# A change to a kernel

A Trainium2 kernel in raw Bass. Each change is traced through the code before it is run; then its result is given, and at the end why.

## The inputs

From the reference program:

~~~python
kernel_name = 'mk_xattn_ffn_d1_seqx_r2_2a6144'
~~~

The reference program's inputs, by name, type and shape:

~~~text
x: float32 [1, 4096, 512]
ctx_1024: float32 [1, 3202, 512]
L0_xattn_Wk: float32 [512, 512]
L0_xattn_Wv: float32 [512, 512]
L0_xattn_bv: float32 [512]
L0_xattn_Wq: float32 [512, 512]
L0_xattn_bq: float32 [512]
L0_xattn_Wo: float32 [512, 512]
L0_xattn_bo: float32 [512]
L0_ffn_w_router: float32 [512, 16]
L0_ffn_w_fc: float32 [16, 512, 256]
L0_ffn_w_gate: float32 [16, 512, 256]
L0_ffn_w_proj: float32 [16, 256, 512]
~~~

## The kernel

This version passes the check below. Parts that the changes do not touch are left out, as marked.

~~~python
from contextlib import ExitStack
import concourse.bass as bass
from concourse import mybir
ALU = mybir.AluOpType
ACT = mybir.ActivationFunctionType
AX_X = mybir.AxisListType.X
F32, F16, BF16, I32 = mybir.dt.float32, mybir.dt.float16, mybir.dt.bfloat16, mybir.dt.int32
P = 128
EPS = 1e-5
XN_S = 2.0 ** 10
W_S = 2.0 ** 10
CTX_S = 2.0 ** 7
Q_S = 2.0 ** 7
# ... lines 14 to 16 left out
def three_passes(pe, out, stationary, moving, first, last):
    s_hi, s_lo = stationary
    m_hi, m_lo = moving
    pe.matmul(out, s_hi, m_hi, start=first, stop=False)
    pe.matmul(out, s_hi, m_lo, start=False, stop=False)
    return pe.matmul(out, s_lo, m_hi, start=False, stop=last)
def build(nc, x, ctx_in, Wk, Wv, bv, Wq, bq, Wo, bo, w_router, w_fc, w_gate, w_proj, out):
    _, T, D = x.shape
    S = ctx_in.shape[1]
    E, _, H = w_fc.shape
    KT = D // P
    NT = T // P
    G4 = 4
    NG = NT // G4
    NK = S // P
    TAIL = S - NK * P
    CAP = 2 * T // E
    SM = float(D) ** -0.5
# ... lines 35 to 39 left out
    x1_dram = nc.dram_tensor("x1_dram", [NT, P, D], F32, kind="Internal").ap()
    rows_dram = nc.dram_tensor("rows_dram", [T, 2 * D], F16, kind="Internal").ap()
    TW = 16
    tbl_dram = nc.dram_tensor("tbl_dram", [2 * E * CAP, TW], F32, kind="Internal").ap()
    eo_dram = nc.dram_tensor("eo_dram", [E * CAP, D], F32, kind="Internal").ap()
    with ExitStack() as whole:
        def sem(name):
            return whole.enter_context(nc.semaphore(name))
        def sb(name, shape, dt, ctx=whole):
            return ctx.enter_context(nc.sbuf_tensor(name, shape, dt))
        ident = sb("ident", [P, P], F32)
        nhalf = sb("nhalf", [P, 1], F32)
        eps_c = sb("eps_c", [P, 1], F32)
        bo_row = sb("bo_row", [P, D], F32)
# ... lines 54 to 56 left out
        SE = sb("SE", [P, NT], F32)
        OH2 = sb("OH2", [P, NT, E], BF16)
# ... lines 59 to 65 stand in the diff
            attend(nc, locals())
        experts(nc, locals())
    return nc
def setup(nc, v):
    sb, sem = v["sb"], v["sem"]
    x_t, ctx2, q_dram, tbl_dram, TW = (v[n] for n in ("x_t", "ctx2", "q_dram", "tbl_dram", "TW"))
    Wk, Wv, bv, Wq, bq, Wo, bo = (v[n] for n in ("Wk", "Wv", "bv", "Wq", "bq", "Wo", "bo"))
    D, S, KT, NT, G4, NG, NK, TAIL, E, CAP = (v[n] for n in ("D", "S", "KT", "NT", "G4", "NG", "NK", "TAIL", "E", "CAP"))
    ident, nhalf, eps_c, bo_row, s_const = (v[n] for n in ("ident", "nhalf", "eps_c", "bo_row", "s_const"))
# ... lines 75 to 88 stand in the diff
        bq_c = sb("bq_c", [P, KT], F32, c)
        bv_c = sb("bv_c", [P, KT], F32, c)
        bo_1 = sb("bo_1", [1, D], F32, c)
# ... lines 92 to 95 left out
        mv = sb("mv", [P, 2], F32, c)
        var_e = sb("var_e", [P, 1], F32, c)
        rstd = sb("rstd", [P, 1], F32, c)
        ZW = E * CAP * TW // P // 4
        zrow = sb("zrow", [P, ZW], F32, c)
        tail_f = sb("tail_f", [TAIL, D], F32, c)
        tail_hi = sb("tail_hi", [TAIL, D], F16, c)
        tail_lo = sb("tail_lo", [TAIL, D], F16, c)
        bank = [c.enter_context(nc.psum_tensor(f"bank{i}", [P, 512], F32)) for i in range(8)]
        s_w = [sem(f"s_w{i}") for i in range(4)]
        s_b = sem("s_b")
        s_x = [sem(f"s_x{i}") for i in range(G4)]
        s_c = [sem(f"s_c{i}") for i in range(3)]
        s_tail = sem("s_tail")
        s_zero = sem("s_zero")
        s_zr = sem("s_zr")
        mv_ready = sem("mv_ready")
# ... lines 113 to 124 stand in the diff
        mm_pe = sem("mm_pe")
        mm_hi = sem("mm_hi")
# ... lines 127 to 133 left out
        wo_pe = sem("wo_pe")
# ... lines 135 to 144 left out
        with nc.Block() as block:
            @block.sync
            def _(sp):
                def load_x(n, k):
                    sp.dma_start(x_raw[:, k, :], x_t[n, :, :]).then_inc(s_x[k], 16)
                def load_c(n, j):
                    sp.dma_start(c_raw[:, j, :], ctx2[bass.ds(n * P, P), :]).then_inc(s_c[j], 16)
                sp.dma_start(w_b[:], Wo.rearrange("(k p) d -> p k d", p=P)).then_inc(s_w[0], 16)
                sp.dma_start(w_a[:], Wv.rearrange("(k p) d -> p k d", p=P)).then_inc(s_w[1], 16)
# ... lines 154 to 187 stand in the diff
            def _(pool):
                pool.memset(ident[:], 0.0).then_inc(s_const, 1)
# ... lines 190 to 194 left out
                pool.affine_select(out=ident[:], in_=ident[:], compare_op=ALU.not_equal, fill=1.0, base=0,
                                   pattern=[[-1, P]], channel_multiplier=1).then_inc(s_const, 1)
                def deviation(n):
                    pool.wait_ge(mv_ready, n + 1)
                    pool.tensor_tensor(var_e[:], mv[:, 1:2], eps_c[:], ALU.add).then_inc(ve_ready, 1)
                    pool.wait_ge(ve_ready, n + 1)
                    pool.tensor_tensor(rstd[:], var_e[:], nhalf[:], ALU.pow).then_inc(rstd_ready, 1)
                def q_low(g, k):
# ... lines 203 to 219 stand in the diff
                act.dma_start(bv_c[:], bv.rearrange("(k p) -> p k", p=P), allow_slow_non_contiguous=True).then_inc(s_b, 16)
                act.dma_start(bo_1[:], bo.rearrange("(a d) -> a d", a=1)).then_inc(s_b, 16)
                act.dma_start(tail_f[:], ctx2[NK * P:S, :]).then_inc(s_tail, 16)
# ... lines 223 to 225 left out
                    act.dma_start(tbl_dram[h * n_zero:(h + 1) * n_zero].rearrange("(p r) c -> p (r c)", p=P),
                                  zrow[:]).then_inc(s_zero, 16)
# ... lines 228 to 247 stand in the diff
                        act.wait_ge(q_lo, G4 * g + k - 1)
                    act.activation(q_f[:, k % 2], bank[4 + k % 2][:], ACT.Identity, bias=qb[:, k:k + 1],
                                   scale=Q_S / (XN_S * W_S)).then_inc(q_f_ready, 1)
# ... lines 251 to 266 stand in the diff
                act.wait_ge(tail_step, 2)
# ... lines 268 to 289 stand in the diff
                act.wait_ge(bo_done, 1)
            @block.vector
            def _(dve):
                def stats(n, k, s_load):
                    dve.wait_ge(s_x[k], s_load)
                    dve.bn_stats(st6[:], x_raw[:, k, :])
                    dve.drain()
# ... lines 297 to 322 stand in the diff
                    dve.tensor_copy(q_st[:, k % 2, :, 0, :],
                                    q_f[:, k % 2].rearrange("p (j c) -> p j c", c=P)).then_inc(q_hi, 1)
                def product_low(u, out, hi, n_hi):
                    dve.wait_ge(mm_hi, n_hi)
                    dve.scalar_tensor_tensor(out=out, in0=bank[4 + u % 2][:], scalar=W_S, in1=hi,
                                             op0=ALU.mult, op1=ALU.subtract).then_inc(mm_free, 1)
# ... lines 329 to 411 stand in the diff
                    times_g(bank[6 + j % 2][:], P, n * P, v_pe)
                def weight_product(u, a, b, first):
                    wait_for(pe, mm_free, first + u - 1)
                    for t in range(KT):
                        last = pe.matmul(bank[4 + u % 2][:], a[:, t, u * P:(u + 1) * P], b[:, t, :],
                                         start=(t == 0), stop=(t == KT - 1))
                    last.then_inc(mm_pe, 1)
                pe.wait_ge(s_const, 5)
                pe.wait_ge(s_w[0], 16)
                for u in range(KT):
                    if u >= 2:
                        pe.wait_ge(wo_sb, u - 1)
                    for t in range(KT):
                        last = pe.transpose(bank[2 + u % 2][:, t * P:(t + 1) * P], w_b[:, t, u * P:(u + 1) * P], ident[:])
                    last.then_inc(wo_pe, 1)
                pe.wait_ge(s_w[1], 16)
# ... lines 428 to 435 stand in the diff
                    pe.matmul(bank[6][:], bv_b[:, t, :], woT[:, t, :], start=(t == 0), stop=False)
                pe.matmul(bank[6][:], ones[0:1, :], bo_1[:], start=False, stop=True).then_inc(bo_pe, 1)
                pe.wait_ge(s_tail, 16)
                for t in range(KT):
                    last = pe.transpose(bank[3][:, t * TAIL:(t + 1) * TAIL], tail_f[:, t * P:(t + 1) * P],
                                        ident[0:TAIL, 0:TAIL])
                last.then_inc(kt_pe, 1)
                pe.wait_ge(s_w[2], 16)
                pe.wait_ge(s_w[3], 16)
                for u in range(KT):
                    weight_product(u, w_b, w_c, KT)
                for u in range(KT):
                    for t in range(KT):
                        last = pe.matmul(bank[7][:, u:u + 1], w_c[:, t, u * P:(u + 1) * P], bq_c[:, t:t + 1],
                                         start=(t == 0), stop=(t == KT - 1))
                last.then_inc(qb_pe, 1)
                pe.wait_ge(mm_free, 2 * KT)
                pe.wait_ge(bo_done, 1)
# ... lines 454 to 476 stand in the diff
def attend(nc, v):
    sb, sem = v["sb"], v["sem"]
    x_t, q_dram, x1_dram, rows_dram, w_router = (v[n] for n in ("x_t", "q_dram", "x1_dram", "rows_dram", "w_router"))
    tbl_dram, TW = v["tbl_dram"], v["TW"]
    D, S, KT, NT, NK, TAIL, E, CAP, SM = (v[n] for n in ("D", "S", "KT", "NT", "NK", "TAIL", "E", "CAP", "SM"))
    ident, nhalf, eps_c, bo_row = (v[n] for n in ("ident", "nhalf", "eps_c", "bo_row"))
    kT, vv, v_tail = v["kT"], v["vv"], v["v_tail"]
    R12, PP, M12, SE, OH2, tot1 = (v[n] for n in ("R12", "PP", "M12", "SE", "OH2", "tot1"))
    NCH = -(-S // 512)
    width = [min(512, S - 512 * c) for c in range(NCH)]
    SKIP = float(1 << 20)
    with ExitStack() as c_:
        def buf(name, shape, dt):
            return sb(name, shape, dt, c_)
        qt = buf("qt", [P, KT, 2 * P], F16)
        s_sb = buf("s_sb", [P, S], F32)
        p_sb = buf("p_sb", [P, S], F32)
        p_hl = buf("p_hl", [P, 2, NK * P], F16)
# ... lines 495 to 504 left out
        x_in = buf("x_in", [P, D], F32)
# ... lines 506 to 511 left out
        mv = buf("mvb", [P, 2], F32)
        var_e = buf("var_eb", [P, 1], F32)
        rstd = buf("rstdb", [P, 1], F32)
# ... lines 515 to 525 left out
        before = buf("before", [P, P], BF16)
# ... lines 527 to 540 left out
        ps_t = c_.enter_context(nc.psum_tensor("ps_t", [P, 512], F32))
        ps_m = c_.enter_context(nc.psum_tensor("ps_m", [P, 512], F32))
# ... lines 543 to 578 left out
        with nc.Block() as block:
            @block.sync
            def _(sp):
                def load_q(t):
                    sp.dma_start(qt[:], q_dram[bass.ds(t, 1)].rearrange("a k p c -> p (a k) c")).then_inc(q_in, 16)
                def load_x(t):
                    sp.dma_start(x_in[:], x_t[bass.ds(t, 1)].rearrange("a p c -> p (a c)")).then_inc(x_ld, 16)
# ... lines 586 to 605 left out
                def step(t, post, more):
                    transpose_p(t, True)
                    if post:
                        store_x1(t - 1)
                        store_rows(t - 1)
                    if more:
                        sp.wait_ge(sc_pe, NCH * (t + 2))
                        load_q(t + 2)
# ... lines 614 to 625 left out
            def _(pool):
# ... lines 627 to 644 left out
                def deviation(t):
                    pool.wait_ge(mv_rdy, t + 1)
                    pool.tensor_tensor(var_e[:], mv[:, 1:2], eps_c[:], ALU.add).then_inc(ve_rdy, 1)
                    pool.wait_ge(ve_rdy, t + 1)
                    pool.tensor_tensor(rstd[:], var_e[:], nhalf[:], ALU.pow).then_inc(rs_rdy, 1)
                def scatter(t):
# ... lines 651 to 657 left out
                    for k in range(2):
                        pool.indirect_dma_start(tbl_dram, bass.IndirectOffsetOnAxis(ap=idx[:, k:k + 1], axis=0),
                                                tok[:], None, bounds_check=2 * E * CAP - 1,
                                                oob_is_err=False).then_inc(scat, 16)
                def step(t):
                    deviation(t - 1)
                    add_bias(t)
                    scatter(t - 1)
# ... lines 666 to 696 left out
                def step(t, post, more):
                    if post:
                        rows_high(t - 1)
                        xT_copy(t - 1)
                    if more:
                        exponentials(t + 1)
                    if post:
                        router_sum(t - 1)
# ... lines 705 to 715 left out
            def _(dve):
# ... lines 717 to 756 left out
                def normed(t):
                    dve.wait_ge(rs_rdy, t + 1)
                    dve.tensor_scalar(xs2[:], x1[:], mv[:, 0:1], rstd[:], ALU.subtract, ALU.mult).then_inc(xs_rdy, 1)
# ... lines 760 to 802 left out
                def step(t, post, more):
                    if post:
                        residual(t - 1)
                    inverse(t)
                    for c in range(NCH if more else 0):
                        evacuate(t + 1, c)
                        if c == 2:
                            if post:
                                normed(t - 1)
                                rows_low(t - 1)
                            tail_in(t)
                    if not more:
                        normed(t - 1)
                        rows_low(t - 1)
                        tail_in(t)
                    if more:
                        bias(t + 1)
                    if post:
                        route(t - 1)
                    if more:
                        low(t + 1)
                    if post:
                        place(t - 1)
# ... lines 826 to 832 left out
                with dve.Fori(2, NT - 1) as t:
# ... lines 834 to 836 left out
                normed(NT - 1)
# ... lines 838 to 843 left out
            def _(pe):
                def scores(t, c):
                    if c == 0:
                        pe.wait_ge(q_in, 16 * (t + 1))
                    wait_for(pe, sc_ev, NCH * t if c < 3 else NCH * t + c - 2)
                    for k in range(KT):
# ... lines 850 to 856 stand in the diff
                    wait_for(pe, tl_rdy, t)
                    pe.transpose(ps_l[0:3 * TAIL, 0:P], tail3[:].rearrange("p a k -> p (a k)"), ident[:]).then_inc(tl_pe, 1)
                def times_values(t, post):
                    wait_for(pe, x1_rdy, t)
                    pe.wait_ge(pT_in, 32 * (t + 1))
                    for k in range(NK):
                        three_passes(pe, acc[:], (pT[:, 0, k, :], pT[:, 1, k, :]), (vv[:, k, 0, :], vv[:, k, 1, :]),
                                     k == 0, False)
                        if post and k == NK // 2:
# ... lines 866 to 868 left out
                def xT_pe_(t):
                    pe.wait_ge(xs_rdy, t + 1)
                    for k in range(KT):
                        last = pe.transpose(ps_t[:, k * P:(k + 1) * P], xs2[:, k * P:(k + 1) * P], ident[:])
                    last.then_inc(xT_pe2, 1)
                def logits(t):
                    pe.wait_ge(xT_ev, t + 1)
                    wait_for(pe, idx_rdy, t)
                    for k in range(KT):
                        last = pe.matmul(ps_m[:, 0:E], xT2[:, k, :], w_r[:, k, :], start=(k == 0), stop=(k == KT - 1))
                    last.then_inc(lg_pe, 1)
# ... lines 880 to 884 left out
                def step(t, post, more):
                    for c in range(NCH if more else 0):
                        scores(t + 1, c)
                        if c == 1:
                            tail_T(t)
                        if c == 4 and post:
                            xT_pe_(t - 1)
                    if not more:
                        tail_T(t)
                        xT_pe_(t - 1)
                    if post:
                        logits(t - 1)
                    times_values(t, post)
# ... lines 898 to 911 left out
def experts(nc, v):
    sb, sem = v["sb"], v["sem"]
    w_fc, w_gate, w_proj, out_t = (v[n] for n in ("w_fc", "w_gate", "w_proj", "out_t"))
    x1_dram, rows_dram, eo_dram = (v[n] for n in ("x1_dram", "rows_dram", "eo_dram"))
    tbl_dram, TW, T, ident = v["tbl_dram"], v["TW"], v["T"], v["ident"]
    D, KT, NT, E, CAP, H = (v[n] for n in ("D", "KT", "NT", "E", "CAP", "H"))
    R12, PP, M12, SE, OH2, tot1 = (v[n] for n in ("R12", "PP", "M12", "SE", "OH2", "tot1"))
    J = CAP // P
    HT = H // P
    XT = NT // E
    SETS, PER = 4, 2
    with ExitStack() as c_:
# ... lines 924 to 939 left out
        rows = buf("rows", [P, J * 2 * D], F16)
        xT = buf("xTe", [P, 2, J, 2, KT, P], F16)
# ... lines 942 to 944 left out
        wg = buf("wg", [P, 2, KT, 2, H], F16)
        wf = buf("wf", [P, 2, KT, 2, H], F16)
        wp = buf("wp", [P, 2, HT, 2, D], F16)
        th = buf("th", [P, HT, CAP], F32)
        hf = buf("hf", [P, HT, CAP], F32)
        hT = buf("hT", [P, 2, HT, 2, CAP], F16)
        o_sb = buf("o_sb", [P, J, D], F32)
        cidx = buf("cidx", [P, NT, 2], I32)
        cw = buf("cw", [P, SETS, PER * 2], F32)
        got = buf("got", [P, SETS, PER * 2, D], F32)
        pg = [c_.enter_context(nc.psum_tensor(f"pg{i}", [P, 512], F32)) for i in range(4)]
        po = [c_.enter_context(nc.psum_tensor(f"po{i}", [P, 512], F32)) for i in range(4)]
# ... lines 957 to 960 left out
        crow_rdy = sem("crow_rdy")
        pe2 = sem("pe2")
        d_rdy = sem("d_rdy")
        x1_in = sem("x1_in")
        gf_rdy = sem("gf_rdy")
        g_in = sem("g_in")
# ... lines 967 to 972 stand in the diff
        h_rdy = sem("h_rdy")
        o_pe, o_ev = sem("o_pe"), sem("o_ev")
        o_out = [sem(f"o_out{i}") for i in range(J)]
# ... lines 976 to 978 left out
        with nc.Block() as block:
            @block.sync
            def _(sp):
                def load_gf(e):
                    sp.dma_start(raw_g[:], w_gate[bass.ds(e, 1)].rearrange("a (k p) h -> p (a k) h", p=P)).then_inc(wg_in, 16)
                    sp.dma_start(raw_f[:], w_fc[bass.ds(e, 1)].rearrange("a (k p) h -> p (a k) h", p=P)).then_inc(wf_in, 16)
                def load_p(e):
                    sp.dma_start(raw_p[:], w_proj[bass.ds(e, 1)].rearrange("a (k p) d -> p (a k) d", p=P)).then_inc(wp_in, 16)
                def store(e, j):
                    sp.wait_ge(o_ev, J * e + j + 1)
                    sp.dma_start(eo_dram[bass.ds(CAP * e + P * j, P), :], o_sb[:, j, :]).then_inc(o_out[j], 16)
# ... lines 990 to 994 left out
                def load_x1(first):
                    sp.dma_start(x1s[:, bass.ds(first, XT), :],
                                 x1_dram[bass.ds(first, XT)].rearrange("n p d -> p n d")).then_inc(x1_in, 16)
                def transpose_rows(b):
                    sp.dma_start_transpose(xT[:, b].rearrange("p j h k c -> p (j h k) c"), rows[:]).then_inc(x_in, 16)
                def step(e, b, before, more_gf, more_p):
                    if more_gf:
                        sp.wait_ge(wgl, 2 * (e + 2))
                        load_gf(e + 2)
                    elif more_p:
                        sp.wait_ge(u_pe, 4 * e)
                    if more_p:
                        sp.wait_ge(g_in, 16 * J * (e + 2))
                    load_x1(XT * e)
                    if more_p:
                        transpose_rows(1 - b)
                    if before:
                        for j in range(J):
                            store(e - 1, j)
# ... lines 1014 to 1021 stand in the diff
                step(1, 1, True, True, True)
                with sp.Fori(1, E // 2 - 1) as m:
# ... lines 1024 to 1027 left out
                for j in range(J):
                    store(E - 1, j)
                with sp.Fori(0, NT // PER) as n:
                    sp.wait_ge(c_use, n + 1)
                    sp.dma_start(out_t[bass.ds(PER * n, PER)].rearrange("n p d -> p n d"),
                                 x1s[:, bass.ds(PER * n, PER), :]).then_inc(y_out, 16)
                sp.wait_ge(y_out, 16 * (NT // PER))
            @block.gpsimd
            def _(pool):
# ... lines 1037 to 1043 stand in the diff
                                                bounds_check=T - 1, oob_is_err=False).then_inc(g_in, 16)
                def collect(n):
                    wait_for(pool, c_use, n - SETS + 1)
                    for j in range(PER):
                        for k in range(2):
                            pool.indirect_dma_start(got[:, n % SETS, 2 * j + k, :], None, eo_dram,
                                                    bass.IndirectOffsetOnAxis(ap=cidx[:, PER * n + j, k:k + 1], axis=0),
                                                    bounds_check=E * CAP - 1, oob_is_err=False).then_inc(c_in[n % SETS], 16)
# ... lines 1052 to 1055 left out
                for j in range(J):
# ... lines 1057 to 1060 left out
            def _(act):
                def gf_high(e, b):
                    wait_for(act, u_pe, 4 * (e - 1))
                    act.wait_ge(wg_in, 16 * (e + 1))
                    act.activation(wg[:, b, :, 0, :], raw_g[:], ACT.Copy, scale=W_S).then_inc(wgh, 1)
                    act.wait_ge(wf_in, 16 * (e + 1))
                    act.activation(wf[:, b, :, 0, :], raw_f[:], ACT.Copy, scale=W_S).then_inc(wgh, 1)
                def p_high(e, b):
                    wait_for(act, o_pe, J * (e - 1))
                    act.wait_ge(wp_in, 16 * (e + 1))
                    act.activation(wp[:, b, :, 0, :], raw_p[:], ACT.Copy, scale=W_S).then_inc(wph, 1)
                def gate_tanh(e, h):
                    act.wait_ge(u_pe, 4 * e + 2 * h + 1)
                    wait_for(act, h_rdy, 2 * e)
                    act.activation(th[:, h, :], pg[2 * h][:], ACT.Tanh, scale=0.5 / (XN_S * W_S)).then_inc(th_rdy, 1)
                def out_rows(e, j):
                    act.wait_ge(o_pe, J * e + j + 1)
                    wait_for(act, o_out[j], 16 * e)
                    act.activation(o_sb[:, j, :], po[j][:], ACT.Copy, scale=1.0 / (H_S * W_S)).then_inc(o_ev, 1)
# ... lines 1080 to 1082 left out
                def step(e, b, down, more):
                    if more:
                        gf_high(e + 1, 1 - b)
                    gate_tanh(e, 0)
                    gate_tanh(e, 1)
                    p_high(e, b)
                    if down:
                        for j in range(J):
                            out_rows(e - 1, j)
# ... lines 1092 to 1100 left out
                act.wait_ge(o_ev, J * E)
            @block.vector
            def _(dve):
                def gf_low(e, b):
                    for raw, w, n in ((raw_g, wg, 1), (raw_f, wf, 2)):
                        dve.wait_ge(wgh, 2 * e + n)
                        dve.scalar_tensor_tensor(out=w[:, b, :, 1, :], in0=raw[:], scalar=W_S, in1=w[:, b, :, 0, :],
                                                 op0=ALU.mult, op1=ALU.subtract).then_inc(wgl, 1)
# ... lines 1109 to 1136 left out
                dve.tensor_tensor(tmp2[:, :, 0], M12[:, :, 1], M12[:, :, 0], ALU.subtract).then_inc(d_rdy, 1)
# ... lines 1138 to 1156 left out
                def step(e, b, more):
                    if more:
                        gf_low(e + 1, 1 - b)
                    hidden(e, 0, b)
                    hidden(e, 1, b)
                    p_low(e, b)
# ... lines 1163 to 1170 left out
                with dve.Fori(0, NT // (PER * SETS)) as m:
                    for i in range(SETS):
                        n = SETS * m + i
                        dve.tensor_copy(cw[:, i, :], pw[:, bass.ds(PER * n, PER), :].rearrange("p n k -> p (n k)"))
                        dve.drain()
                        dve.wait_ge(c_in[i], 2 * PER * 16 * (m + 1))
                        for q in range(2):
                            for j in range(PER):
                                y = x1s[:, bass.ds(PER * n + j, 1), :].rearrange("p a d -> p (a d)")
                                last = dve.scalar_tensor_tensor(out=y, in0=got[:, i, 2 * j + q, :],
                                                                scalar=cw[:, i, 2 * j + q:2 * j + q + 1], in1=y,
                                                                op0=ALU.mult, op1=ALU.add)
                            if q == 0:
                                dve.drain()
                        last.then_inc(c_use, 1)
            @block.tensor
            def _(pe):
# ... lines 1188 to 1194 stand in the diff
                        last = three_passes(pe, pg[u][:].rearrange("p (j c) -> p j c", c=P),
                                            (w[:, b, k, 0, h * P:(h + 1) * P], w[:, b, k, 1, h * P:(h + 1) * P]),
                                            (xT[:, b, :, 0, k, :], xT[:, b, :, 1, k, :]), k == 0, k == KT - 1)
                    last.then_inc(u_pe, 1)
                def down(e, j, b):
# ... lines 1200 to 1202 left out
                    wait_for(pe, o_ev, J * (e - 1) + j + 1)
                    for k in range(HT):
                        last = three_passes(pe, po[j][:],
                                            (hT[:, b, k, 0, j * P:(j + 1) * P], hT[:, b, k, 1, j * P:(j + 1) * P]),
                                            (wp[:, b, k, 0, :], wp[:, b, k, 1, :]), k == 0, k == HT - 1)
                    last.then_inc(o_pe, 1)
                def step(e, b, before):
                    for u in range(4):
                        up(e, u, b)
                    if before:
                        for j in range(J):
                            down(e - 1, j, 1 - b)
                pe.wait_ge(tbl_in, 32)
                for h in range(2):
                    last = pe.transpose(pg[0][:, h * E * J:(h + 1) * E * J],
                                        tbl[:, h, :].rearrange("m (c w) -> m c w", w=TW)[:, :, 0], ident[0:E * J, 0:E * J])
                last.then_inc(tbl_pe, 1)
# ... lines 1220 to 1246 left out
~~~

## The check

Each version is built for the chip and then run in the instruction-level simulator with its race detector on. The run must end, and the outputs must be finite and agree with the reference within bounds. A version can fail by a data race, a semaphore race, a deadlock, NaN or inf, wrong values, a read of memory that it has not written, or a refusal by the build. The simulator fills memory that was never written with NaN and refuses most reads of bytes that still belong to an earlier tile.

## Change 1, to the kernel above

~~~diff
--- before.py
+++ after.py
@@ -59,7 +59,8 @@
         tot1 = sb("tot1", [P, E], F32)
         s_const = sem("s_const")
         with ExitStack() as attn:
-            kT = sb("kT", [P, KT, 2, S], F16, attn)
+            S_PAD = -(-S // 16) * 16
+            kT = sb("kT", [P, 2 * KT, S_PAD], F16, attn)
             vv = sb("vv", [P, NK, 2, D], F16, attn)
             v_tail = sb("v_tail", [3 * TAIL, D], F16, attn)
             setup(nc, locals())
@@ -75,14 +76,16 @@
     kT, vv, v_tail = v["kT"], v["vv"], v["v_tail"]
     with ExitStack() as c:
         x_raw = sb("x_raw", [P, G4, D], F32, c)
-        xs = sb("xs", [P, G4, D], F32, c)
-        c_raw = sb("c_raw", [P, 3, D], F32, c)
-        xnT = sb("xnT", [P, 2, KT, 2, G4 * P], F16, c)
+        xs = sb("xs", [P, 2, D], F32, c)
+        x16 = sb("x16", [P, 2, 2 * D], F16, c)
+        c16 = sb("c16", [P, 2, 2 * D], F16, c)
+        xnT = sb("xnT", [P, 2, 2 * KT, G4 * P], F16, c)
         q_f = sb("q_f", [P, 2, G4 * P], F32, c)
         q_st = sb("q_st", [P, 2, G4, 2, P], F16, c)
         m_w = sb("m_w", [P, KT, 2, D], F16, c)
         g_w = sb("g_w", [P, KT, 2, D], F16, c)
         w_a = sb("w_a", [P, KT, D], F32, c)
+        c_raw = w_a[:, 0:3, :]
         w_b = sb("w_b", [P, KT, D], F32, c)
         w_c = sb("w_c", [P, KT, D], F32, c)
         woT = sb("woT", [P, KT, D], F32, c)
@@ -113,12 +116,12 @@
         ve_ready = sem("ve_ready")
         rstd_ready = sem("rstd_ready")
         xs_ready = sem("xs_ready")
-        xT_pe = sem("xT_pe")
-        xT_hi = sem("xT_hi")
-        xT_lo = sem("xT_lo")
-        c_pe = sem("c_pe")
+        x_hi = sem("x_hi")
+        x_lo = sem("x_lo")
+        xT_in = [sem(f"xT_in{i}") for i in range(G4)]
         c_hi = sem("c_hi")
         c_lo = sem("c_lo")
+        cT_in = [sem(f"cT_in{i}") for i in range(3)]
         v_pe = sem("v_pe")
         v_hi = sem("v_hi")
         v_lo = sem("v_lo")
@@ -154,34 +157,49 @@
                 for k in range(G4):
                     load_x(k, k)
                 sp.dma_start(w_c[:], Wk.rearrange("(k p) d -> p k d", p=P)).then_inc(s_w[2], 16)
-                sp.wait_ge(wo_pe, KT)
-                sp.dma_start(w_b[:], Wq.rearrange("(k p) d -> p k d", p=P)).then_inc(s_w[3], 16)
-                for j in range(3):
-                    load_c(j, j)
+                def transpose_x(k, b):
+                    sp.dma_start_transpose(xnT[:, b, :, k * P:(k + 1) * P], x16[:, k % 2]).then_inc(xT_in[k], 16)
+                def transpose_c(n, j, slot):
+                    sp.dma_start_transpose(kT[:, :, bass.ds(n * P, P)], c16[:, slot]).then_inc(cT_in[j], 16)
                 def store_q(g, k):
                     sp.wait_ge(q_hi, G4 * g + k + 1)
                     sp.wait_ge(q_lo, G4 * g + k + 1)
                     sp.dma_start(q_dram[bass.ds(g * G4, G4), k].rearrange("j p c -> p j c"),
                                  q_st[:, k % 2].rearrange("p j h c -> p j (h c)")).then_inc(q_out[k % 2], 16)
-                for n in range(G4, 3 * G4):
-                    sp.wait_ge(xs_ready, n - G4 + 1)
-                    load_x(n, n % G4)
-                def step(g, more_x, more_c):
+                for k in range(G4):
+                    sp.wait_ge(x_lo, k + 1)
+                    load_x(G4 + k, k)
+                    transpose_x(k, 0)
+                sp.wait_ge(wo_pe, KT)
+                sp.dma_start(w_b[:], Wq.rearrange("(k p) d -> p k d", p=P)).then_inc(s_w[3], 16)
+                sp.wait_ge(mm_pe, KT)
+                for j in range(3):
+                    load_c(j, j)
+                def step(g, b, next_x, more_x, more_c):
                     for k in range(G4):
-                        if more_c and k < 3:
-                            sp.wait_ge(c_pe, 3 * g + k + 1)
-                            load_c(3 * (g + 1) + k, k)
+                        if next_x:
+                            sp.wait_ge(x_lo, G4 * (g + 1) + k + 1)
+                            if more_x:
+                                load_x(G4 * (g + 2) + k, k)
+                            transpose_x(k, 1 - b)
+                        if k < 3:
+                            sp.wait_ge(c_lo, 3 * g + k + 1)
+                            if more_c:
+                                load_c(3 * (g + 1) + k, k)
+                            elif k == 0:
+                                load_c(NK - 1, 0)
+                            transpose_c(3 * g + k, k, (b + k) % 2)
+                        elif not more_c:
+                            sp.wait_ge(c_lo, NK)
+                            transpose_c(NK - 1, 0, 0)
                         store_q(g, k)
-                        if more_x:
-                            sp.wait_ge(xs_ready, G4 * (g + 2) + k + 1)
-                            load_x(G4 * (g + 3) + k, k)
-                with sp.Fori(0, NG - 3) as g:
-                    step(g, True, True)
-                step(NG - 3, False, True)
-                step(NG - 2, False, True)
-                sp.wait_ge(c_pe, 3 * (NG - 1) + 1)
-                load_c(NK - 1, 0)
-                step(NG - 1, False, False)
+                step(0, 0, True, True, True)
+                with sp.Fori(1, NG - 3, 2) as g:
+                    step(g, 1, True, True, True)
+                    step(g + 1, 0, True, True, True)
+                step(NG - 3, 1, True, True, True)
+                step(NG - 2, 0, True, False, True)
+                step(NG - 1, 1, False, False, False)
                 for i in range(2):
                     sp.wait_ge(q_out[i], 16 * NG * 2)
             @block.gpsimd
@@ -203,17 +221,17 @@
                     pool.wait_ge(q_hi, G4 * g + k + 1)
                     pool.tensor_tensor(q_st[:, k % 2, :, 1, :], q_f[:, k % 2].rearrange("p (j c) -> p j c", c=P),
                                        q_st[:, k % 2, :, 0, :], ALU.subtract).then_inc(q_lo, 1)
-                for n in range(2 * G4):
+                for n in range(G4 + 1):
                     deviation(n)
-                def step(g, more_x):
+                def step(g, more_x, last_x):
                     for k in range(G4):
-                        if more_x:
-                            deviation(G4 * (g + 2) + k)
+                        if more_x and not (last_x and k == G4 - 1):
+                            deviation(G4 * (g + 1) + k + 1)
                         q_low(g, k)
                 with pool.Fori(0, NG - 2) as g:
-                    step(g, True)
-                step(NG - 2, False)
-                step(NG - 1, False)
+                    step(g, True, False)
+                step(NG - 2, True, True)
+                step(NG - 1, False, False)
             @block.scalar
             def _(act):
                 act.dma_start(bq_c[:], bq.rearrange("(k p) -> p k", p=P), allow_slow_non_contiguous=True).then_inc(s_b, 16)
@@ -228,20 +246,18 @@
                 def product_high(u, out):
                     act.wait_ge(mm_pe, u + 1)
                     act.activation(out, bank[4 + u % 2][:], ACT.Copy, scale=W_S).then_inc(mm_hi, 1)
-                def xT_high(g, k, b):
-                    act.wait_ge(xT_pe, G4 * g + k + 1)
-                    act.activation(xnT[:, b, :, 0, k * P:(k + 1) * P],
-                                   bank[k % 2][:].rearrange("p (t c) -> p t c", c=P), ACT.Copy,
-                                   scale=XN_S).then_inc(xT_hi, 1)
+                def x_high(g, k, slot):
+                    act.wait_ge(xs_ready, G4 * g + k + 1)
+                    wait_for(act, xT_in[(k + 2) % G4], 16 * (g + 1 if k >= 2 else g))
+                    act.activation(x16[:, slot, 0:D], xs[:, slot, :], ACT.Copy, scale=XN_S).then_inc(x_hi, 1)
                 def values_high(n, j):
                     act.wait_ge(v_pe, n + 1)
                     act.activation(vv[:, bass.ds(n, 1), 0, :].rearrange("p a d -> p (a d)"), bank[6 + j % 2][:],
                                    ACT.Copy, scale=1.0 / W_S).then_inc(v_hi, 1)
-                def ctx_high(n, j):
-                    act.wait_ge(c_pe, n + 1)
-                    act.activation(kT[:, :, 0, bass.ds(n * P, P)],
-                                   bank[2 + j % 2][:].rearrange("p (t c) -> p t c", c=P),
-                                   ACT.Copy, scale=CTX_S).then_inc(c_hi, 1)
+                def ctx_high(g, j, slot):
+                    act.wait_ge(s_c[j], 16 * (g + 1))
+                    wait_for(act, cT_in[(j + 1) % 3], 16 * (g + 1 if j == 2 else g))
+                    act.activation(c16[:, slot, 0:D], c_raw[:, j, :], ACT.Copy, scale=CTX_S).then_inc(c_hi, 1)
                 def q_float(g, k):
                     act.wait_ge(mm_pe, 2 * KT + G4 * g + k + 1)
                     if k >= 2 or not isinstance(g, int) or g > 0:
@@ -251,16 +267,17 @@
                 for u in range(KT):
                     act.wait_ge(wo_pe, u + 1)
                     act.activation(woT[:, u, :], bank[2 + u % 2][:], ACT.Copy).then_inc(wo_sb, 1)
+                for k in range(G4):
+                    x_high(0, k, k % 2)
                 for u in range(KT):
                     product_high(u, g_w[:, u, 0, :])
-                for k in range(G4):
-                    xT_high(0, k, 0)
+                x_high(1, 0, 0)
                 act.wait_ge(bo_pe, 1)
                 act.activation(bo_row[:], bank[6][:], ACT.Copy).then_inc(bo_done, 1)
                 for u in range(KT):
                     product_high(KT + u, m_w[:, u, 0, :])
                 act.wait_ge(kt_pe, 1)
-                act.activation(kT[:, :, 0, NK * P:S], bank[3][:, 0:KT * TAIL].rearrange("p (t c) -> p t c", c=TAIL),
+                act.activation(kT[:, 0:KT, NK * P:S], bank[3][:, 0:KT * TAIL].rearrange("p (t c) -> p t c", c=TAIL),
                                ACT.Copy, scale=CTX_S).then_inc(kt_hi, 1)
                 act.wait_ge(vt_pe, 1)
                 act.activation(tail_hi[:], bank[7][0:TAIL, :], ACT.Copy, scale=1.0 / W_S).then_inc(tail_step, 1)
@@ -268,22 +285,24 @@
                 for i, part in enumerate((tail_hi, tail_hi, tail_lo)):
                     act.dma_start(v_tail[TAIL * i:TAIL * (i + 1), :], part[:]).then_inc(s_vt, 16)
                 act.wait_ge(qb_ready, 1)
-                def step(g, b, more):
+                def step(g, b, more_x, last_x):
                     for k in range(G4):
-                        if more:
-                            xT_high(g + 1, k, 1 - b)
                         if k < 3:
-                            ctx_high(3 * g + k, k)
-                        elif not more:
-                            ctx_high(NK - 1, 0)
+                            ctx_high(g, k, (b + k) % 2)
+                        elif not more_x:
+                            ctx_high(NG, 0, 0)
+                        if more_x and not (last_x and k == G4 - 1):
+                            x_high(g + 1 if k < G4 - 1 else g + 2, (k + 1) % G4, (k + 1) % 2)
+                        q_float(g, k)
                         if k > 0:
                             values_high(3 * g + k - 1, k - 1)
-                        q_float(g, k)
-                step(0, 0, True)
-                with act.Fori(1, NG - 1, 2) as g:
-                    step(g, 1, True)
-                    step(g + 1, 0, True)
-                step(NG - 1, 1, False)
+                step(0, 0, True, False)
+                with act.Fori(1, NG - 3, 2) as g:
+                    step(g, 1, True, False)
+                    step(g + 1, 0, True, False)
+                step(NG - 3, 1, True, False)
+                step(NG - 2, 0, True, True)
+                step(NG - 1, 1, False, False)
                 values_high(NK - 1, 0)
                 act.wait_ge(s_vt, 48)
                 act.wait_ge(s_zero, 16 * 8)
@@ -297,26 +316,22 @@
                     dve.bn_aggr(mv[:], st6[:]).then_inc(mv_ready, 1)
                 def normed(n, k):
                     dve.wait_ge(rstd_ready, n + 1)
-                    dve.tensor_scalar(xs[:, k, :], x_raw[:, k, :], mv[:, 0:1], rstd[:],
+                    dve.tensor_scalar(xs[:, k % 2, :], x_raw[:, k, :], mv[:, 0:1], rstd[:],
                                       ALU.subtract, ALU.mult).then_inc(xs_ready, 1)
-                def xT_low(g, k, b):
-                    dve.wait_ge(xT_hi, G4 * g + k + 1)
-                    dve.scalar_tensor_tensor(out=xnT[:, b, :, 1, k * P:(k + 1) * P],
-                                             in0=bank[k % 2][:].rearrange("p (t c) -> p t c", c=P), scalar=XN_S,
-                                             in1=xnT[:, b, :, 0, k * P:(k + 1) * P],
-                                             op0=ALU.mult, op1=ALU.subtract).then_inc(xT_lo, 1)
+                def x_low(n, slot):
+                    dve.wait_ge(x_hi, n + 1)
+                    dve.scalar_tensor_tensor(out=x16[:, slot, D:2 * D], in0=xs[:, slot, :], scalar=XN_S,
+                                             in1=x16[:, slot, 0:D], op0=ALU.mult, op1=ALU.subtract).then_inc(x_lo, 1)
                 def values_low(n, j):
                     dve.wait_ge(v_hi, n + 1)
                     dve.scalar_tensor_tensor(out=vv[:, bass.ds(n, 1), 1, :].rearrange("p a d -> p (a d)"),
                                              in0=bank[6 + j % 2][:], scalar=1.0 / W_S,
                                              in1=vv[:, bass.ds(n, 1), 0, :].rearrange("p a d -> p (a d)"),
                                              op0=ALU.mult, op1=ALU.subtract).then_inc(v_lo, 1)
-                def ctx_low(n, j):
+                def ctx_low(n, j, slot):
                     dve.wait_ge(c_hi, n + 1)
-                    dve.scalar_tensor_tensor(out=kT[:, :, 1, bass.ds(n * P, P)],
-                                             in0=bank[2 + j % 2][:].rearrange("p (t c) -> p t c", c=P), scalar=CTX_S,
-                                             in1=kT[:, :, 0, bass.ds(n * P, P)],
-                                             op0=ALU.mult, op1=ALU.subtract).then_inc(c_lo, 1)
+                    dve.scalar_tensor_tensor(out=c16[:, slot, D:2 * D], in0=c_raw[:, j, :], scalar=CTX_S,
+                                             in1=c16[:, slot, 0:D], op0=ALU.mult, op1=ALU.subtract).then_inc(c_lo, 1)
                 def q_high(g, k):
                     wait_for(dve, q_out[k % 2], 16 * (2 * g + k // 2))
                     dve.wait_ge(q_f_ready, G4 * g + k + 1)
@@ -329,83 +344,71 @@
                 for k in range(G4):
                     stats(k, k, 16)
                     normed(k, k)
+                    x_low(k, k % 2)
                 dve.wait_ge(s_b, 48)
                 for k in range(KT):
                     dve.tensor_scalar(bv_b[:, k, :], ones[:], bv_c[:, k:k + 1], None, ALU.mult).then_inc(bvb, 1)
                 for u in range(KT):
                     product_low(u, g_w[:, u, 1, :], g_w[:, u, 0, :], u + 1)
-                for k in range(G4):
-                    xT_low(0, k, 0)
-                for k in range(G4):
-                    stats(G4 + k, k, 32)
-                    normed(G4 + k, k)
+                stats(G4, 0, 32)
+                normed(G4, 0)
+                x_low(G4, 0)
                 for u in range(KT):
                     product_low(u, m_w[:, u, 1, :], m_w[:, u, 0, :], KT + u + 1)
                 dve.wait_ge(qb_pe, 1)
                 dve.tensor_scalar(qb[:], bank[7][:, 0:KT], Q_S, None, ALU.mult).then_inc(qb_ready, 1)
                 dve.wait_ge(kt_hi, 1)
-                dve.scalar_tensor_tensor(out=kT[:, :, 1, NK * P:S],
+                dve.scalar_tensor_tensor(out=kT[:, KT:2 * KT, NK * P:S],
                                          in0=bank[3][:, 0:KT * TAIL].rearrange("p (t c) -> p t c", c=TAIL),
-                                         scalar=CTX_S, in1=kT[:, :, 0, NK * P:S],
+                                         scalar=CTX_S, in1=kT[:, 0:KT, NK * P:S],
                                          op0=ALU.mult, op1=ALU.subtract).then_inc(kt_lo, 1)
                 dve.wait_ge(tail_step, 1)
                 dve.scalar_tensor_tensor(out=tail_lo[:], in0=bank[7][0:TAIL, :], scalar=1.0 / W_S, in1=tail_hi[:],
                                          op0=ALU.mult, op1=ALU.subtract).then_inc(tail_step, 1)
-                def step(g, b, more, more_x):
+                def step(g, b, more_x, last_x):
                     for k in range(G4):
-                        if more_x:
-                            stats(G4 * (g + 2) + k, k, 16 * (g + 3))
-                        if more:
-                            xT_low(g + 1, k, 1 - b)
+                        tile = more_x and not (last_x and k == G4 - 1)
+                        n, slot = G4 * (g + 1) + k + 1, (k + 1) % G4
+                        if tile:
+                            stats(n, slot, 16 * (g + 2 if k < G4 - 1 else g + 3))
                         if k < 3:
-                            ctx_low(3 * g + k, k)
-                        elif not more:
-                            ctx_low(NK - 1, 0)
+                            ctx_low(3 * g + k, k, (b + k) % 2)
+                        elif not more_x:
+                            ctx_low(NK - 1, 0, 0)
+                        if tile:
+                            normed(n, slot)
+                            x_low(n, slot % 2)
+                        q_high(g, k)
                         if k > 0:
                             values_low(3 * g + k - 1, k - 1)
-                        if more_x:
-                            normed(G4 * (g + 2) + k, k)
-                        q_high(g, k)
-                step(0, 0, True, True)
+                step(0, 0, True, False)
                 with dve.Fori(1, NG - 3, 2) as g:
-                    step(g, 1, True, True)
-                    step(g + 1, 0, True, True)
-                step(NG - 3, 1, True, True)
-                step(NG - 2, 0, True, False)
+                    step(g, 1, True, False)
+                    step(g + 1, 0, True, False)
+                step(NG - 3, 1, True, False)
+                step(NG - 2, 0, True, True)
                 step(NG - 1, 1, False, False)
                 values_low(NK - 1, 0)
             @block.tensor
             def _(pe):
-                def xT(g, k):
-                    pe.wait_ge(xs_ready, G4 * g + k + 1)
-                    if not isinstance(g, int) or G4 * g + k >= 2:
-                        pe.wait_ge(xT_lo, G4 * g + k - 1)
-                    for t in range(KT):
-                        last = pe.transpose(bank[k % 2][:, t * P:(t + 1) * P], xs[:, k, t * P:(t + 1) * P], ident[:])
-                    last.then_inc(xT_pe, 1)
-                def cT(n, j, g1):
-                    pe.wait_ge(s_c[j], 16 * g1)
-                    wait_for(pe, c_lo, n if j == 0 else n - 1)
-                    for t in range(KT):
-                        last = pe.transpose(bank[2 + j % 2][:, t * P:(t + 1) * P], c_raw[:, j, t * P:(t + 1) * P], ident[:])
-                    last.then_inc(c_pe, 1)
                 def q_mm(g, k, b):
                     if k == 0:
-                        pe.wait_ge(xT_lo, G4 * (g + 1))
+                        for i in range(G4):
+                            pe.wait_ge(xT_in[i], 16 * (g + 1))
                     if k >= 2 or not isinstance(g, int) or g > 0:
                         pe.wait_ge(q_f_ready, G4 * g + k - 1)
                     for t in range(KT):
                         last = three_passes(pe, bank[4 + k % 2][:],
                                             (m_w[:, t, 0, k * P:(k + 1) * P], m_w[:, t, 1, k * P:(k + 1) * P]),
-                                            (xnT[:, b, t, 0, :], xnT[:, b, t, 1, :]), t == 0, t == KT - 1)
+                                            (xnT[:, b, t, :], xnT[:, b, KT + t, :]), t == 0, t == KT - 1)
                     last.then_inc(mm_pe, 1)
                 def times_g(out, n_rows, col, done):
                     for t in range(KT):
-                        last = three_passes(pe, out, (kT[:, t, 0, bass.ds(col, n_rows)], kT[:, t, 1, bass.ds(col, n_rows)]),
+                        last = three_passes(pe, out, (kT[:, t, bass.ds(col, n_rows)], kT[:, KT + t, bass.ds(col, n_rows)]),
                                             (g_w[:, t, 0, :], g_w[:, t, 1, :]), t == 0, t == KT - 1)
                     last.then_inc(done, 1)
-                def values(n, j):
-                    pe.wait_ge(c_lo, n + 1)
+                def values(n, j, g):
+                    pe.wait_ge(cT_in[j], 16 * (g + 1))
                     wait_for(pe, v_lo, n if j == 0 else n - 1)
                     if isinstance(n, int) and n == 1:
                         pe.wait_ge(tail_step, 2)
@@ -428,8 +431,6 @@
                 pe.wait_ge(wo_sb, KT)
                 for u in range(KT):
                     weight_product(u, w_a, woT, 0)
-                for k in range(G4):
-                    xT(0, k)
                 pe.wait_ge(s_b, 48)
                 pe.wait_ge(bvb, KT)
                 for t in range(KT):
@@ -454,23 +455,17 @@
                 pe.wait_ge(qb_ready, 1)
                 pe.wait_ge(kt_lo, 1)
                 times_g(bank[7][0:TAIL, :], TAIL, NK * P, vt_pe)
-                def step(g, b, more):
+                def step(g, b):
                     for k in range(G4):
-                        if more:
-                            xT(g + 1, k)
-                        if k < 3:
-                            cT(3 * g + k, k, g + 1)
-                        elif not more:
-                            cT(NK - 1, 0, NG + 1)
+                        q_mm(g, k, b)
                         if k > 0:
-                            values(3 * g + k - 1, k - 1)
-                        q_mm(g, k, b)
-                step(0, 0, True)
+                            values(3 * g + k - 1, k - 1, g)
+                step(0, 0)
                 with pe.Fori(1, NG - 1, 2) as g:
-                    step(g, 1, True)
-                    step(g + 1, 0, True)
-                step(NG - 1, 1, False)
-                values(NK - 1, 0)
+                    step(g, 1)
+                    step(g + 1, 0)
+                step(NG - 1, 1)
+                values(NK - 1, 0, NG)
 def wait_for(engine, semaphore, n):
     if not isinstance(n, int) or n > 0:
         engine.wait_ge(semaphore, n)
@@ -850,7 +845,7 @@
                         q_hi, q_lo = qt[:, k, 0:P], qt[:, k, P:2 * P]
                         lo, hi = 512 * c, 512 * c + width[c]
                         last = three_passes(pe, sc[c % 3][:, 0:width[c]], (q_hi, q_lo),
-                                            (kT[:, k, 0, lo:hi], kT[:, k, 1, lo:hi]), k == 0, k == KT - 1)
+                                            (kT[:, k, lo:hi], kT[:, KT + k, lo:hi]), k == 0, k == KT - 1)
                     last.then_inc(sc_pe, 1)
                 def tail_T(t):
                     pe.wait_ge(tail_rdy, t + 1)
@@ -967,6 +962,7 @@
         wg_in, wf_in, wp_in = sem("wg_in"), sem("wf_in"), sem("wp_in")
         wgh, wgl = sem("wgh"), sem("wgl")
         wph, wpl = sem("wph"), sem("wpl")
+        x0_in = sem("x0_in")
         x_in = sem("x_in")
         u_pe = sem("u_pe")
         th_rdy = sem("th_rdy")
@@ -1014,8 +1010,10 @@
                     if more_p:
                         sp.wait_ge(wpl, e + 1)
                         load_p(e + 1)
-                sp.wait_ge(g_in, 16 * J)
-                transpose_rows(0)
+                for j in range(J):
+                    sp.wait_ge(g_in, 16 * (j + 1))
+                    sp.dma_start_transpose(xT[:, 0, j].rearrange("p h k c -> p (h k) c"),
+                                           rows[:, 2 * D * j:2 * D * (j + 1)]).then_inc(x0_in, 16)
                 sp.wait_ge(wgl, 2)
                 load_gf(1)
                 step(0, 0, False, True, True)
@@ -1037,7 +1035,9 @@
                 pool.iota(rr[:], [[0, E], [P, J]], base=0, channel_multiplier=1,
                           allow_small_or_imprecise_dtypes=True).then_inc(e_const, 1)
                 def gather(e):
-                    wait_for(pool, x_in, 16 * e)
+                    if e == 1:
+                        pool.wait_ge(x0_in, 16 * J)
+                    wait_for(pool, x_in, 16 * (e - 1))
                     for j in range(J):
                         pool.indirect_dma_start(rows[:, 2 * D * j:2 * D * (j + 1)], None, rows_dram,
                                                 bass.IndirectOffsetOnAxis(ap=gidx[:, e, j:j + 1], axis=0),
@@ -1188,7 +1188,9 @@
                 def up(e, u, b):
                     h, w = u // 2, (wg, wf)[u % 2]
                     if u == 0:
-                        pe.wait_ge(x_in, 16 * (e + 1))
+                        if isinstance(e, int) and e == 0:
+                            pe.wait_ge(x0_in, 16 * J)
+                        wait_for(pe, x_in, 16 * e)
                         pe.wait_ge(wgl, 2 * (e + 1))
                         wait_for(pe, h_rdy, 2 * e)
                     for k in range(KT):
~~~

### Trace

1. Hunks in diff order.
 - `kT` becomes `[P, 2 * KT, S_PAD]`, hi in planes 0..KT-1 and lo in KT..2KT-1.
 - `setup` buffers: `xs` has 2 slots, `x16` and `c16` are new f16 staging, `xnT` is reshaped, and `c_raw` aliases `w_a[:, 0:3, :]`.
 - Semaphores: `x_hi`, `x_lo`, `xT_in[4]` and `cT_in[3]` replace the PE-transpose ones.
 - SP: DMA transposes, new prologue order, new `step`.
 - Pool: deviations run one tile ahead.
 - ACT: `x_high`, `ctx_high`. DVE: `x_low`, `ctx_low`.
 - PE: `xT` and `cT` removed, `q_mm` and `values` wait on transposes.
 - `scores` uses the new `kT` indexing.
 - `experts`: `x0_in` is added, the first transpose is split per j, and `gather` and `up` waits change.

2. Layout. `x16[:, k % 2]` is [128, 2D], hi columns first. Its transpose fills `xnT[:, b, :, k*P:(k+1)*P]`, with plane t from columns t*128. Planes 0..KT-1 are hi and KT+t are lo, matching `xnT[:, b, t, :], xnT[:, b, KT + t, :]`. `kT` follows the same rule in `times_g`, `scores` and both tail writes. Padding beyond S is never read, because widths stop at S. The operands are 2-byte, go to SBUF, and are issued from SP, as the Trainium skill requires for the plain DMA transpose. All of them ride one stream. `S_PAD` keeps plane pitches at multiples of 32 bytes. Layout agrees.

3. Can `load_c` overwrite `w_a` under a reader? SP first does `sp.wait_ge(mm_pe, KT)`. The first KT increments are `weight_product(u, w_a, woT, 0)`. Count KT+1 needs `s_w[3]`, a later product. Every printed `w_a` read is finished by then, so the alias is ordered.

4. `xs` and `x16`. Tile n uses slot n%2. `normed(n)` rewrites `xs` after `x_low(n-2)` on DVE, and that instruction had waited for `x_hi` n-1, so ACT's read is over too. `x_high(g, k)` waits `xT_in[(k + 2) % G4]`:
 - k=2, g=0: `xT_in[0] >= 16`, tile 0.
 - g=1, k=0: `xT_in[2] >= 16`, tile 2.
 - g=2, k=1: `xT_in[3] >= 32`, tile 7 for tile 9.
 Each is tile n-2. Transpose n+4 on the same semaphore follows `x_lo` n+5, which follows ACT's wait for transpose n in `x_high(n+2)`. No two increments of one `xT_in` overlap.

5. `c16`. Slot `(b + k) % 2` is the parity of 3g+k. `ctx_high` at j=0 waits `cT_in[1] >= 16g`, at j=1 `cT_in[2] >= 16g`, at j=2 `cT_in[0] >= 16(g+1)`: each is n-2. The last call, `ctx_high(NG, 0, 0)`, waits `s_c[0] >= 16(NG+1)`. That load is issued by `load_c(NK - 1, 0)` at SP's last step, k=0, after `c_lo` has covered the prior reader. The final count of `c_lo` is 3NG+1 = NK, matching `sp.wait_ge(c_lo, NK)`. Closed by those counts.

6. Does a transpose overwrite `xnT[1-b]` while PE still reads it? In step g, group g+1 lands where `q_mm(g-1)` read. SP has just passed `store_q(g-1, 3)`, which waits `q_hi` 4(g-1)+4. That follows `q_f_ready`, which follows the final `mm_pe` of group g-1. In step 0 the half is unused. The store's waits close it.

7. Deadlock in `setup`?
 - Prologue: SP's `x_lo` loop needs DVE and ACT, and ACT's `x_high` stands behind its waits for `wo_pe`, fed by `s_w[0]` and constants. `stats(G4, 0, 32)` has its load from that loop.
 - Step 0, k=0: `x_lo >= 5` is reached by the prologue's fifth tile.
 - Step g, k: the `x_lo` needed comes from the previous k; `c_lo` is produced before `q_high`, and `store_q` needs only this k's q.
 - Step NG-2: tiles 4(NG-1)+1 to +3 are made at k=0..2, and SP consumes up to 4NG at k=3.
 - Last: `values(NK - 1, 0, NG)` needs `cT_in[0] >= 16(NG+1)`, issued at k=3 of step NG-1.
 Pool makes 5 deviations, then 4 per step, then 3 at NG-2: 4NG in all. No cycle appears.

8. Banks. The transposes into banks 0 to 3 by `xT` and `cT` vanish along with their readers. Bank 3's tail transpose still follows `pe.wait_ge(wo_sb, KT)`. Banks 6/7 keep the `v_lo` waits, and `q_mm(0, ...)` follows `mm_free >= 2 * KT`. Space: `c_raw` goes and `xs` halves, which outweighs the new staging and small padding.

9. `gather` and `up`. `e == 1` waits `x0_in >= 16 * J`; later e waits `x_in >= 16(e-1)`. `x_in` now counts only transposes for e>=1, so gather(2) waits 16, the transpose of e=1. `up(0)` waits `x0_in` in full, and `up(1)` waits `x_in >= 16`. The direct index `gidx[:, e, ...]` beside `bass.ds` for loop registers suggests a Python `e`, though the calls are left out. The counts are consistent.

10. The split first transpose. SP now does, for each j, `sp.wait_ge(g_in, 16 * (j + 1))`, then transposes `rows[:, 2 * D * j:2 * D * (j + 1)]`. The question is whether `g_in >= 16` proves gather j=0 landed. Pool's `gather(0)` issues, in `for j in range(J)`, `pool.indirect_dma_start(rows[:, 2 * D * j...` with `.then_inc(g_in, 16)`, and no wait stands between the J DMAs. `up` views a 512-column bank as `(j c)` with c=128, and `po` has four banks indexed by j, so J is at most 4; the split itself points to J > 1. All J gathers can be in flight on one semaphore.

11. By hand for J=4: if gather 0 has posted 10 of its 16 and gather 1 has posted 6, `g_in` is 16. SP issues transpose 0 while the remaining shares of `rows[:, 0:2*D]` are unwritten. The Trainium skill states that a DMA's sixteen engine increments arrive independently, and that two DMAs in flight sharing a semaphore can let an early threshold pass before the first has landed. Same-queue issue does not make the first 16 increments gather 0's. The replaced line waited for `16 * J`, where the total leaves no ambiguity. Thresholds 32 and 48 share the fault; only 64 is sound. No other printed line orders gather 0 before transpose 0.

12. Elsewhere, `x0_in` is incremented by J transposes in flight together, but both of its waiters ask for all `16 * J`. That use is sound.

13. Forecast: the attention rewrite holds by its counts. The intermediate `g_in` waits can be met by increments from different gathers. That is visible from the wait structure on every schedule, whereas stale rows being read depends on timing. A semaphore race should be the first report; a data race on `rows` is the same fault's second face. The remaining doubt is whether the detector treats gathers of one queue as ordered.

Verdict before the run: it fails with a semaphore race (chance of passing: 13 in 100).

### Result

The version failed with a semaphore race.

~~~text
SemaphoreRace: SP (I-3827) waits for semaphore $201 g_in >= 16, which can be met by Pool (I-4083) (incremented it to 16) and also by Pool (I-4092) (incremented it to 64): on hardware the wait may pass after either.
~~~

## Trying a fix

Steps 10 and 11 found this fault. SP (I-3827) is the first split wait, `g_in` >= 16. Pool (I-4083), at 16, and Pool (I-4092), at 64, are likely gathers 0 and 3 of `gather(0)`, unordered among themselves. Pool must order the first set, which keeps the split and every count.

~~~diff
--- before.py
+++ after.py
@@ -1040,4 +1040,6 @@
                     wait_for(pool, x_in, 16 * (e - 1))
                     for j in range(J):
+                        if e == 0:
+                            wait_for(pool, g_in, 16 * j)
                         pool.indirect_dma_start(rows[:, 2 * D * j:2 * D * (j + 1)], None, rows_dram,
                                                 bass.IndirectOffsetOnAxis(ap=gidx[:, e, j:j + 1], axis=0),
~~~

Gather j of expert 0 is issued only after `g_in` holds all 16j earlier increments, so each SP threshold names exactly one gather, and later increments follow the counted ones. Transpose j can still run beside gather j + 1. Totals and later waits on `g_in` stay, and no semaphore is added. Pool waits only on DMAs already issued, so no cycle arises. The remaining doubt is the left-out calls of `gather`, and any fault the first one hid. Chance of passing: 88 in 100.

The patched version passed the check.

The run confirms that the race on `g_in` is gone and that no second fault appears in the simulator; the patched version was not run on a chip. The patch cures the fault but orders more than needed: gather j + 1 of expert 0 now waits for gather j, so those four gathers no longer overlap. A semaphore per gather would have kept that overlap. The reading of I-4083 and I-4092 is marked as likely, since no printed line carries those numbers.

## Why change 1 failed

The deciding rule is in the Trainium skill's DMA page: engines finish independently, and a threshold on a semaphore shared by DMAs in flight can pass before the earlier DMA has landed, with stale data observed on trn2. A chip could therefore transpose stale rows.

Before the change, `sp.wait_ge(g_in, 16 * J)` protected these lines: it asked for the whole total, which only all the gathers together can supply.

The trace in hindsight. The forecast was right, and steps 10 and 11 decided it. Step 10 bounds J at 4 from above. The 64 in the message fixes it: the gathers of expert 1 wait for all of `x0_in`, so four gathers of expert 0 must have raised `g_in` that far.

The result settles step 13's doubt for this wait: the increments of these gathers on one queue are not treated as ordered. Its data race on `rows` never came as a separate report. The sound use of `x0_in` in step 12 stays in the patched version.

Step 9 rested partly on left-out calls of `gather`. The pass supports its reading, because the test `e == 0` in the patch takes effect only if the first call gets a Python 0.

To carry over. When one wait for the total of several DMAs in flight is split into per-DMA waits, check that each partial threshold can be reached only after every DMA it guards has landed. On a semaphore shared by DMAs that nothing orders, only the full total is safe.
